# A change to a kernel

A Trainium2 kernel in Tile for eight cores. Each change is traced through the code before it is run; then its result is given, and at the end why.

## The inputs

From the reference program:

~~~python
kernel_name = 'mk_hybrid_d1_jaxref_r8_8d0e67'
~~~

The reference program's inputs, by name, type and shape, before any split over the cores:

~~~text
L0_attn_a_x: bfloat16 [1, 2048, 256]
L0_attn_a_Wq: bfloat16 [256, 256]
L0_attn_a_Wk: bfloat16 [64, 256]
L0_attn_a_Wv: bfloat16 [64, 256]
L0_attn_a_Wo: bfloat16 [256, 256]
L0_attn_a_bo: bfloat16 [256]
L0_attn_a_q_norm_w: bfloat16 [16]
L0_attn_a_k_norm_w: bfloat16 [16]
L0_attn_b_Wa: bfloat16 [256, 256]
L0_attn_b_Wx: bfloat16 [256, 256]
L0_attn_b_ba: bfloat16 [256]
L0_attn_b_bx: bfloat16 [256]
L0_attn_b_Lam: bfloat16 [256]
L0_ffn_gate_weight: bfloat16 [64, 256]
L0_ffn_Wg: bfloat16 [64, 176, 256]
L0_ffn_Wu: bfloat16 [64, 176, 256]
L0_ffn_Wd: bfloat16 [64, 256, 176]
L0_ffn_Sg: bfloat16 [352, 256]
L0_ffn_Su: bfloat16 [352, 256]
L0_ffn_Sd: bfloat16 [256, 352]
~~~

## The kernel

This version passes the check below. Parts that the changes do not touch are left out, as marked.

~~~python
import numpy as np
from concourse import mybir, bass
from concourse.kernels.custom_comms.mesh import tile_mesh_alltoall_device, tile_mesh_allgather_device
F32 = mybir.dt.float32
F16 = mybir.dt.float16
BF = mybir.dt.bfloat16
I16 = mybir.dt.int16
U32 = mybir.dt.uint32
AF = mybir.ActivationFunctionType
ALU = mybir.AluOpType
AX = mybir.AxisListType
ALL = [list(range(8))]
BIG = 30000.0
CHUNKS = ((0, 1), (1, 1), (2, 2), (4, 2), (6, 2))
def input_shard_spec():
    gh = ("core_b", "hbm")
    abh = ("core_a", "core_b", "hbm")
    return {
        "L0_attn_a_Wq": (gh, None),
        "L0_attn_a_Wk": (gh, None),
        "L0_attn_a_Wv": (gh, None),
        "L0_ffn_Wg": (abh, None, None),
        "L0_ffn_Wu": (abh, None, None),
        "L0_ffn_Wd": (abh, None, None),
    }
def _bf(a):
    return np.ascontiguousarray(a).astype(mybir.dt.np(BF))
def _tables():
    T = 2048
# ... lines 30 to 34 left out
    for pid in range(8):
# ... lines 36 to 49 left out
        lt = np.tile((np.arange(8) < pid).astype(np.float32), (128, 1))
        rows.append(np.concatenate([cos[tk].reshape(128, -1), sin[tk].reshape(128, -1), cos[tq].reshape(128, -1), sin[tq].reshape(128, -1), lt, 1 - lt], axis=1))
        masks.append(mb.reshape(128, 256))
    return np.stack(rows).astype(np.float32), _bf(np.stack(masks))
def _consts():
    p = np.arange(128)
# ... lines 56 to 65 left out
    io = np.tile(np.repeat(np.concatenate([np.arange(16), np.arange(6)]), 8).astype(np.float32), (128, 1))
# ... lines 67 to 72 left out
    ebase = np.tile(eb, (128, 1))
    f = np.concatenate([np.repeat(tok.reshape(128, 16), 8, axis=1), io, dm, ebase, np.eye(128)], axis=1).astype(np.float32)
    return _bf(np.eye(128)), _bf(np.concatenate([tri, ones, sh1, sh2], axis=1)), f
def kernel(tc, ins, outs):
    nc = tc.nc
    V, A, G, PE = nc.vector, nc.scalar, nc.gpsimd, nc.tensor
# ... lines 79 to 89 left out
    ENG = mybir.EngineType
    st = contextlib.ExitStack()
    with st:
        cp = st.enter_context(tc.tile_pool(name="cp", bufs=1))
        wn = st.enter_context(tc.tile_pool(name="wn", bufs=1))
        wp = st.enter_context(tc.tile_pool(name="wp", bufs=2))
        dr = st.enter_context(tc.tile_pool(name="dr", bufs=1, space=bass.MemoryType.DRAM))
        s = pid // 4
        x3 = x[0].rearrange("(j r i two) c -> two r i j c", r=2, i=64, two=2)
        xsb = cp.tile([128, 16, 256], BF, name="xsb")
        xsv = xsb[:].rearrange("p (j r) c -> p r j c", r=2)
        wqkv = cp.tile([96, 256], BF, name="wqkv")
        idb = cp.tile([128, 128], BF, name="idb")
# ... lines 103 to 106 left out
        for r in range(2):
            nc.sync.dma_start(out=xsv[0:64, r], in_=x3[bass.ds(par[1 - r], 1), r].rearrange("o i j c -> (o i) j c"))
            nc.scalar.dma_start(out=xsv[64:128, r], in_=x3[bass.ds(par[r], 1), r].rearrange("o i j c -> (o i) j c"))
        nc.gpsimd.dma_start(out=idb[:], in_=t_eye[:, :])
        tb = cp.tile([128, 400], F32, name="tb")
        nc.gpsimd.dma_start(out=tb[:], in_=t_core[bass.ds(pid, 1)].rearrange("o p c -> (o p) c"))
        nw = cp.tile([128, 32], BF, name="nw")
        nc.gpsimd.dma_start(out=nw[:, 0:16], in_=ins["L0_attn_a_q_norm_w"].rearrange("(o c) -> o c", o=1).broadcast_to([128, 16]))
        nc.gpsimd.dma_start(out=nw[:, 16:32], in_=ins["L0_attn_a_k_norm_w"].rearrange("(o c) -> o c", o=1).broadcast_to([128, 16]))
        cb = cp.tile([128, 512], BF, name="cb")
        nc.gpsimd.dma_start(out=cb[:], in_=t_cb[:, :])
        mbT = cp.tile([128, 2, 128], BF, name="mbT")
        nc.gpsimd.dma_start(out=mbT[:].rearrange("p r c -> p (r c)"), in_=t_mask[bass.ds(pid, 1)].rearrange("o p c -> (o p) c"))
        cs = cp.tile([128, 520], F32, name="cs")
        xres = cp.tile([128, 2, 256], BF, name="xres")
        o = 0
        def cut(n):
            nonlocal o
            r = cs[:, o : o + n]
            o += n
            return r
        tok_f, io_f, dmk, amk, ebase, idf = cut(128), cut(176), cut(8), cut(16), cut(64), cut(128)
        tri, ones, sh1, sh2 = (cb[:, 128 * i : 128 * i + 128] for i in range(4))
# ... lines 130 to 132 left out
        eps = cp.tile([128, 4], F32, name="eps")
        G.memset(eps[:, 0:1], 1e-5)
        G.memset(eps[:, 1:2], 0.25)
        nid = cp.tile([128, 128], BF, name="nid")
        G.tensor_scalar(out=nid[:], in0=idb[:], scalar1=-4096.0, scalar2=None, op0=ALU.mult)
        nat = st.enter_context(tc.tile_pool(name="nat", bufs=1))
        ogn = nat.tile([128, 3, 2, 256], BF, name="ogn")
        gwn = nat.tile([64, 256], BF, name="gwn")
        sgn = nat.tile([88, 2, 4, 256], BF, name="sgn")
        sdn = nat.tile([128, 2, 352], BF, name="sdn")
        gun = nat.tile([88, 2, 8, 2, 256], BF, name="gun")
        dn = nat.tile([128, 8, 2, 176], BF, name="dn")
        vecs = wn.tile([128, 8], BF, name="vecs")
        bo = wn.tile([128, 256], BF, name="bo")
        guT = wn.tile([128, 8, 2, 2, 2, 88], BF, name="guT")
        dT = wn.tile([88, 8, 2, 256], BF, name="dT")
        sgT = wn.tile([128, 2, 2, 4, 88], BF, name="sgT")
        sdT = wn.tile([88, 4, 256], BF, name="sdT")
        oT = wn.tile([128, 3, 2, 256], BF, name="oT")
        gwT = wn.tile([128, 2, 2, 64], BF, name="gwT")
        gws = nat.tile([64, 2, 256], BF, name="gws")
        gwm = nat.tile([64, 1], F32, name="gwm")
        tokt = cp.tile([128, 128], F16, name="tokt")
        tokh = tokt[:].rearrange("p (t e) -> p t e", e=8)
        iot = cp.tile([128, 176], I16, name="iot")
        dmh = cp.tile([128, 8], F16, name="dmh")
        io16, io6 = (t.rearrange("p (a e) -> p a e", e=8) for t in (iot[:, 0:128], iot[:, 128:176]))
        def weight_loads():
# ... lines 161 to 173 left out
            nc.sync.dma_start(out=cs[:], in_=t_cf[:, :])
            nc.sync.dma_start(out=xres[:], in_=x[0].rearrange("(d p s) c -> d p s c", d=8, p=128)[bass.ds(pid, 1)].rearrange("o p s c -> (o p) s c"))
        jobs = []
        for i in range(3):
# ... lines 178 to 187 left out
        vf = cp.tile([128, 6], F32, name="vf")
        ysb = cp.tile([128, 8, 64], F32, name="ysb")
        t0 = cp.tile([128, 2], F32, name="lt0")
        t1 = cp.tile([128, 2], F32, name="lt1")
        with tc.tile_pool(name="ap", bufs=1) as ap, tc.tile_pool(name="as", bufs=2) as asb:
            KT = ap.tile([128, 16, 128], BF, name="KT")
            QT = ap.tile([128, 2, 8, 128], BF, name="QT")
            vv = ap.tile([128, 16, 33], BF, name="vv")
            with tc.tile_pool(name="psP", bufs=8, space=bass.MemoryType.PSUM) as psP:
                def pps():
                    return psP.tile([128, 512], F32, name="p", tag="p")
                pvz = ap.tile([128, 396], BF, name="pvz")
                G.memset(pvz[:], 0.0)
                G.memset(vv[:, :, 16:17], 1.0)
                kaug = ap.tile([128, 16, 64], BF, name="kaug")
                qaug = ap.tile([128, 8, 2, 2, 64], BF, name="qaug")
                G.memset(kaug[:, :, 48:64], 0.0)
                G.memset(qaug[:, :, :, :, 48:64].rearrange("p j a b c -> p (j a b) c"), 0.0)
                def tables(n, cos_, sin_, wofs, nm):
                    w = nw[:, wofs : wofs + 16].rearrange("p (u f) -> p u f", u=2).unsqueeze(1).to_broadcast([128, n, 2, 8])
                    r = []
                    for k, tr in ((0, cos_), (1, sin_)):
                        t = ap.tile([128, n, 16], F32, name=f"{nm}tab{k}")
                        G.tensor_tensor(out=t[:].rearrange("p n (u f) -> p n u f", u=2), in0=tr.unsqueeze(2).to_broadcast([128, n, 2, 8]), in1=w, op=ALU.mult)
                        r.append(t)
                    return r
                rt_q = tables(8, cosq, sinq, 0, "q")
                rt_k = tables(16, cosk, sink, 16, "k")
                wm = ap.tile([96, 2], F32, name="wm")
# ... lines 217 to 220 left out
                wh = ap.tile([96, 2, 256], BF, name="wh")
                V.tensor_scalar(out=wh[:, 0], in0=wqkv[:], scalar1=wm[:, 1:2], scalar2=None, op0=ALU.add)
                V.scalar_tensor_tensor(out=wh[:, 1], in0=wqkv[:], scalar=wm[:, 1:2], in1=wh[:, 0], op0=ALU.add, op1=ALU.subtract)
                wT = ap.tile([128, 2, 2, 96], BF, name="wT")
# ... lines 225 to 230 left out
                xT = ap.tile([128, 2, 8, 2, 128], BF, name="xT")
                for r in range(2):
                    for q2_ in range(2):
# ... lines 234 to 238 left out
                        for ck in range(2):
                            A.copy(xT[:, ck, 4 * q2_ : 4 * q2_ + 4, r, :], ptb[:, ck * 512 : ck * 512 + 512].rearrange("p (b c) -> p b c", b=4))
                pkv = pps()
                kvv = pkv[:].rearrange("p (b c) -> p b c", c=32)
# ... lines 243 to 256 left out
                q2 = ap.tile([128, 32, 16], F32, name="q2")
                A.activation(out=q2[:].rearrange("p h c -> p (h c)"), in_=pq[:], func=AF.Square)
                kv = ap.tile([128, 16, 32], F32, name="kv")
                A.copy(kv[:].rearrange("p b c -> p (b c)"), pkv[:])
                k2 = ap.tile([128, 16, 16], F32, name="k2")
                G.tensor_tensor(out=k2[:], in0=kv[:, :, 0:16], in1=kv[:, :, 0:16], op=ALU.mult)
                bst = ap.tile([128, 16, 6], F32, name="bst")
# ... lines 264 to 266 left out
                dm_ = ap.tile([128, 16], F32, name="dm_")
                va = ap.tile([128, 16], F32, name="va")
# ... lines 269 to 272 left out
                std = ap.tile([128, 16], F32, name="std")
                A.activation(out=std[:], in_=va[:], func=AF.Sqrt, scale=1.0 / 256)
                stb = ap.tile([128, 16], BF, name="stb")
# ... lines 276 to 280 left out
                sq = ap.tile([128, 48], F32, name="sq")
                rt = ap.tile([128, 48], F32, name="rt")
                den = ap.tile([128, 48], F32, name="den")
# ... lines 284 to 294 left out
                rstd = ap.tile([128, 16], F32, name="rstd")
                V.reciprocal(rstd[:], std[:])
                def rope(E_, src, n, h, cw, sw, rinv, dst, second, lo, nm):
                    bc = lambda t: t[:].unsqueeze(2).to_broadcast([128, n, h, 16])
                    sv = src.rearrange("p n (h c) -> p n h c", h=h)
                    t1 = ap.tile([128, n, h, 16], F32, name=nm + "t1")
                    t2 = ap.tile([128, n, h, 16], F32, name=nm + "t2")
                    ro = ap.tile([128, n, h, 16], F32, name=nm + "ro")
# ... lines 303 to 310 left out
                    E_.tensor_copy(hi, ro[:])
                    A.copy(sec, ro[:])
                    E_.tensor_tensor(out=low, in0=ro[:], in1=hi, op=ALU.subtract)
                kdst = lambda c: kaug[:, :, 16 * c : 16 * c + 16].unsqueeze(2)
# ... lines 315 to 317 left out
                vn = ap.tile([128, 16, 16], F32, name="vn")
# ... lines 319 to 324 left out
                def kts(k8, pool_tile):
                    ptb = pool_tile[:].bitcast(BF)
                    for i in range(8):
                        for g in range(2):
                            PE.transpose(ptb[64 * g : 64 * g + 64, i * 128 : i * 128 + 128], kaug[:, 8 * k8 + i], idb[:])
                    return lambda eng: eng(KT[:, 8 * k8 : 8 * k8 + 8].rearrange("p b c -> p (b c)"), ptb)
                def qts(hp):
                    ptb = pps()[:].bitcast(BF)
                    for j in range(8):
                        PE.transpose(ptb[:, j * 128 : j * 128 + 128], qaug[:, j, hp].rearrange("p b c -> p (b c)"), idb[:])
                    V.tensor_copy(QT[:, hp].rearrange("p b c -> p (b c)"), ptb)
                qts(0)
                kts(0, pps())(A.copy)
                qts(1)
            QTf = QT[:].rearrange("p h j c -> p h (j c)")
            with tc.tile_pool(name="psA", bufs=2, space=bass.MemoryType.PSUM) as psA, tc.tile_pool(name="psV", bufs=1, space=bass.MemoryType.PSUM) as psV, \
                    tc.tile_pool(name="psM", bufs=1, space=bass.MemoryType.PSUM) as psM, tc.manual_schedule(engines={ENG.PE, ENG.Activation, ENG.DVE}):
                pv = [psV.tile([128, 396], F32, name=f"pv{i}") for i in range(3)]
# ... lines 343 to 353 left out
                NS = len(strips)
                sS, sT, sP = {}, {}, {}
                def do_qk(i):
                    b, hp, nh, c0, w = strips[i]
                    stl = psA.tile([128, 2, 512], F32, name="st", tag="st")
                    diag = c0 == 64 * b
                    ovs = [stl[:, g, 0 : nh * w].rearrange("p (h c) -> p h c", h=nh) for g in range(2)]
                    for g in range(2):
                        PE.matmul(ovs[g], lhsT=KT[64 * g : 64 * g + 64, b], rhs=QTf[64 * g : 64 * g + 64, hp : hp + nh, c0 : c0 + w], start=True, stop=not diag)
                    if diag:
                        for g in range(2):
                            PE.matmul(ovs[g][:, :, 0:64], lhsT=mbT[64 * g : 64 * g + 64, b % 2, :],
                                      rhs=idb[64 * g : 64 * g + 64, 64 * g : 64 * g + 64].unsqueeze(1).to_broadcast([64, nh, 64]), start=False, stop=True)
                    sS[i] = stl
                def do_tanh(i):
                    w = strips[i][2] * strips[i][4]
                    tt = asb.tile([128, 2, 512], F32, name="tt", tag="tt", bufs=3)
                    A.activation(out=tt[:, :, 0:w], in_=sS.pop(i)[:, :, 0:w], func=AF.Tanh, scale=1.0 / 200)
                    sT[i] = tt
                def do_exp(i):
                    w = strips[i][2] * strips[i][4]
                    pp = asb.tile([128, 1024], F32, name="pp", tag="pp", bufs=4)
                    A.activation(out=pp[:, 0 : 2 * w].rearrange("p (k c) -> p k c", k=2), in_=sT.pop(i)[:, :, 0:w], func=AF.Exp, scale=50.0)
                    pl = asb.tile([128, 1024], BF, name="pl", tag="pl", bufs=3)
                    hv = pp[:].bitcast(BF).rearrange("p (c two) -> p c two", two=2)[:, :, 1]
                    V.tensor_tensor(out=pl[:, 0 : 2 * w], in0=pp[:, 0 : 2 * w], in1=hv[:, 0 : 2 * w], op=ALU.subtract)
                    sP[i] = (hv, pl)
                def do_pv(i):
# ... lines 382 to 384 left out
                    for g in range(2):
                        for hh in range(nh):
                            c = c0
                            while c < c0 + w:
                                n = min(c - c % 128 + 128, c0 + w) - c
                                tiles.append((n, c % 128, c // 128, 2 * (hp + hh) + g, (g * nh + hh) * w + c - c0))
                                c += n
                    for n, r0, j, h, q in sorted(tiles, key=lambda t: t[:2]):
                        ov = pvv[j // 3][r0 : r0 + n, j % 3, h]
                        PE.matmul(ov, lhsT=hv[:, q : q + n], rhs=vv[:, b], start=False, stop=False, skip_group_check=True)
                        PE.matmul(ov[:, 0:17], lhsT=pl[:, q : q + n], rhs=vv[:, b, 0:17], start=False, stop=False, skip_group_check=True)
                def finalise(k):
                    j0, nj_ = 3 * k, (3, 3, 2)[k]
                    pj = pv[k][:, 0 : nj_ * 132].rearrange("p (a c) -> p a c", c=33)
                    rc = asb.tile([128, 12], F32, name="rc", tag="rc")
                    yl = asb.tile([128, 12, 16], F32, name="yl", tag="yl")
                    m = nj_ * 4
                    V.reciprocal(rc[:, 0:m], pj[:, :, 16])
                    V.tensor_copy(yl[:, 0:m], pj[:, :, 17:33])
                    V.tensor_tensor(out=yl[:, 0:m], in0=pj[:, :, 0:16], in1=yl[:, 0:m], op=ALU.add)
                    V.tensor_tensor(out=ysb[:, j0 : j0 + nj_].rearrange("p j (h c) -> p (j h) c", h=4), in0=yl[:, 0:m], in1=rc[:, 0:m].unsqueeze(2).to_broadcast([128, m, 16]), op=ALU.mult)
                def do_job(k):
                    items, npart, dst = jobs[k]
                    ptb = psM.tile([128, 512], F32, name="m", tag="m")[:].bitcast(BF)
                    c = 0
                    for a_ in items:
                        n = a_.shape[0]
                        PE.transpose(ptb[0:npart, c : c + n], a_, idb[0:n, 0:n])
                        c += n
                    return lambda: V.tensor_copy(dst, ptb[0:npart, 0:c])
                do_qk(0)
                do_tanh(0)
# ... lines 417 to 421 left out
                for i in range(NS):
# ... lines 423 to 448 left out
                    if i == 20:
                        kt1 = kts(1, psM.tile([128, 512], F32, name="m", tag="m"))
# ... lines 451 to 453 left out
                        nj += 1
                    if i >= 1:
                        do_pv(i - 1)
                do_pv(NS - 1)
                finalise(2)
                A.activation(out=t0[:], in_=t0[:], func=AF.Ln, bias=1.0)
                A.activation(out=eps[:, 2:3], in_=t0[:, 0:1], func=AF.Sqrt, scale=0.0)
                V.tensor_tensor(out=t0[:], in0=t0[:], in1=t1[:], op=ALU.add)
                V.tensor_scalar(out=t0[:], in0=t0[:], scalar1=-4.0, scalar2=None, op0=ALU.mult)
                V.tensor_scalar(out=vf[:, 0:4], in0=vf[:, 0:4], scalar1=0.5, scalar2=None, op0=ALU.mult)
                assert nj == len(jobs) and evac is None
        psX = st.enter_context(tc.tile_pool(name="psX", bufs=8, space=bass.MemoryType.PSUM))
        st.enter_context(tc.manual_schedule(engines={ENG.PE, ENG.Activation, ENG.DVE}))
        def xps():
            return psX.tile([128, 512], F32, name="x", tag="x")
        yin = cp.tile([128, 2, 256], F32, name="yin")
        tile_mesh_alltoall_device(tc, yin[:].rearrange("p s (g f) -> p (s g) f", g=4), ysb[:], replica_groups=ALL)
        FL = "p a b -> p (a b)"
        one1 = ones[0:1, 0:128]
        px = [xps() for _ in range(2)]
        po = [xps() for _ in range(2)]
        for oc in range(2):
            ocs = slice(oc * 128, oc * 128 + 128)
            PE.matmul(px[oc][:, 0:256].rearrange("p (s c) -> p s c", s=2), lhsT=bo[0:1, ocs], rhs=one1.unsqueeze(1).to_broadcast([1, 2, 128]), start=True, stop=False)
            for s_ in range(2):
                PE.matmul(px[oc][:, s_ * 128 : s_ * 128 + 128], lhsT=xres[:, s_, ocs], rhs=idb[:], start=False, stop=False)
        for s_ in range(2):
            PE.matmul(po[s_][:, 0:256], lhsT=one1, rhs=bo[0:1, :], start=True, stop=False)
            PE.matmul(po[s_][:, 0:256], lhsT=idb[:], rhs=xres[:, s_], start=False, stop=False)
        y2 = (wp.tile([128, 2, 2, 128], BF, name="yh"), wp.tile([128, 2, 2, 128], BF, name="yl_"))
        for ck in range(2):
            pt = xps()
            for s_ in range(2):
                PE.transpose(pt[:, s_ * 128 : s_ * 128 + 128], yin[:, s_, ck * 128 : ck * 128 + 128], idf)
            pv2 = pt[:, 0:256].rearrange("p (s c) -> p s c", s=2)
            A.copy(y2[0][:, ck], pv2)
            V.tensor_tensor(out=y2[1][:, ck], in0=pv2, in1=y2[0][:, ck], op=ALU.subtract)
        x1T = (cp.tile([128, 2, 2, 128], BF, name="x1Th"), cp.tile([128, 2, 2, 128], BF, name="x1Tl"))
        x1 = cp.tile([128, 2, 256], F32, name="x1")
        for ck, h, oc in ((0, 0, 0), (0, 0, 1), (0, 1, 0), (0, 1, 1), (1, 0, 0), (1, 1, 0), (1, 0, 1), (1, 1, 1)):
            PE.matmul(px[oc][:, 0:256], lhsT=oT[:, 0, ck, oc * 128 : oc * 128 + 128], rhs=y2[h][:, ck].rearrange("p s c -> p (s c)"), start=False, stop=(ck + h == 2))
        def po_mm(s_):
            for ck in range(2):
                for h in range(2):
                    PE.matmul(po[s_][:, 0:256], lhsT=y2[h][:, ck, s_], rhs=oT[:, 0, ck], start=False, stop=(ck + h == 2))
        po_mm(0)
        for oc in range(2):
            pv2 = px[oc][:, 0:256].rearrange("p (s c) -> p s c", s=2)
            A.copy(x1T[0][:, oc], pv2)
            V.tensor_tensor(out=x1T[1][:, oc], in0=pv2, in1=x1T[0][:, oc], op=ALU.subtract)
        class Norm:
            def __init__(self, xi, pool, nm, out, rout):
                self.xi, self.out, self.r = xi, out, rout
                self.bs = pool.tile([128, 6], F32, name=nm + "bs")
                self.m2 = pool.tile([128, 2], F32, name=nm + "mv")
            def stats(self):
                V.bn_stats(out=self.bs[:], in_=self.xi)
                V.bn_aggr(out=self.m2[:], in_=self.bs[:])
                A.activation(out=self.r, in_=self.m2[:, 1:2], func=AF.Sqrt, bias=eps[:, 0:1])
            def apply(self):
                V.reciprocal(self.r, self.r)
                V.tensor_scalar(out=self.out, in0=self.xi, scalar1=self.m2[:, 0:1], scalar2=self.r, op0=ALU.subtract, op1=ALU.mult)
        def moe(xi, gT, natural, precise, L, mp, sink, mid):
            rdt = F32 if precise else BF
            W = 2 if precise else 1
            pg = xps()
            for s_ in range(2):
                n = 0
# ... lines 522 to 525 left out
            xl = mp.tile([128, 2, 256], F32, name=L + "xl")
            rs = mp.tile([128, 2], F32, name=L + "rs")
            nrm = [Norm(xi[:, s_], mp, f"{L}n{s_}", xl[:, s_], rs[:, s_ : s_ + 1]) for s_ in range(2)]
            natural()
            lgp = pg[:, 0:128].rearrange("p (s g e) -> p s g e", s=2, g=8)
            gm = mp.tile([128, 2, 8], F32, name=L + "gm")
            g8 = mp.tile([128, 2, 8], F32, name=L + "g8")
            gk = mp.tile([128, 2, 8], F32, name=L + "gk")
            ml = mp.tile([128, 2, 8, 8], F32, name=L + "ml")
            t8 = mp.tile([128, 2, 8], F32, name=L + "t8")
            mks = mp.tile([128, 8, 24], BF, name=L + "mks")
# ... lines 537 to 546 left out
            ms = mp.tile([128, 8, 8], BF, name=L + "ms")
            G.tensor_copy(ms[:], mks[:, :, 16:24])
            lg = mp.tile([128, 2, 64], F32, name=L + "lg")
            A.copy(lg[:].rearrange("p s e -> p (s e)"), pg[:, 0:128])
            for n_ in nrm:
                n_.stats()
            for n_ in nrm:
                n_.apply()
            xr = xl
            if not precise:
                xr = mp.tile([128, 2, 256], BF, name=L + "xr")
                A.copy(xr[:], xl[:])
            mE = mp.tile([128, 8, 24], BF, name=L + "mE")
            mA = mp.tile([128, 8, 64], BF, name=L + "mA")
            xd = dr.tile([2048, 256], rdt, name=L + "xd")
            with tc.collective(replica_groups=ALL, shared_outs=[mE[:], mA[:], xd[:]], sems=3) as cc:
                r0, r1, r2 = cc.sems
                i0 = cc.remote_dma_broadcast_einops(mE[:], mks[:], remote_sem=r0, rearrange="R p S f -> S p R f")
                i1 = cc.remote_dma_broadcast_einops(mA[:], ms[:].rearrange("p d e -> p (d e)"), remote_sem=r1, repeat="R p f -> S p R f")
                i2 = cc.remote_dma_broadcast_einops(xd[:].rearrange("(R p s) c -> p R (s c)", p=128, s=2), xr[:].rearrange("p s c -> p (s c)"), remote_sem=r2, repeat="R p f -> S p R f")
                cc.wait_inc(r0, i0, acquire=[mE[:]])
                cc.wait_inc(r1, i1, acquire=[mA[:]])
                cc.wait_inc(r2, i2, acquire=[xd[:]])
            xs = [mp.tile([128, 2, 256], BF, name=f"{L}xs{h}") for h in range(W)]
            hs = mp.tile([88, 4, 256], F32, name=L + "hs")
            hsh = [mp.tile([88, 4, 256], BF, name=f"{L}hsh{h}") for h in range(W)]
            acc = mp.tile([128, 2, 256], F32, name=L + "acc")
            sps = {}
            def sh_rows():
                pt = xps()
                pvx = pt[:] if precise else pt[:].bitcast(BF)[:, 0:512]
                for ck in range(2):
                    for s_ in range(2):
                        c = (ck * 2 + s_) * 128
                        PE.transpose(pvx[:, c : c + 128], xr[:, s_, ck * 128 : ck * 128 + 128], idf if precise else idb[:])
                A.copy(xs[0][:].rearrange(FL), pvx)
                sps["x"] = pvx
            def sh_rows_lo():
                pvx = sps.pop("x")
                if precise:
                    V.tensor_tensor(out=xs[1][:].rearrange(FL), in0=pvx, in1=xs[0][:].rearrange(FL), op=ALU.subtract)
            def sh_up(k):
                sps[k] = xps()
                for i in range(2):
                    n = 0
                    for ck in range(2):
                        for t in xs:
                            PE.matmul(sps[k][0:88, i * 256 : i * 256 + 256], lhsT=sgT[:, ck, i, k], rhs=t[:, ck], start=(n == 0), stop=(n == 2 * W - 1))
                            n += 1
                A.activation(out=hs[:, k], in_=sps[k][0:88, 0:256], func=AF.Silu)
            def sh_mul(k):
                p = sps.pop(k)
                if precise:
                    V.tensor_tensor(out=hs[:, k], in0=p[0:88, 256:512], in1=hs[:, k], op=ALU.mult)
                    A.copy(hsh[0][:, k], hs[:, k])
                else:
                    V.tensor_tensor(out=hsh[0][:, k], in0=p[0:88, 256:512], in1=hs[:, k], op=ALU.mult)
            def sh_lo(k):
                if precise:
                    V.tensor_tensor(out=hsh[1][:, k], in0=hs[:, k], in1=hsh[0][:, k], op=ALU.subtract)
            def sh_down(s_):
                pso = xps()
                n = 0
                for k in range(4):
                    for t in hsh:
                        PE.matmul(pso[:, 0:256], lhsT=t[:, k, s_ * 128 : s_ * 128 + 128], rhs=sdT[:, k], start=(n == 0), stop=(n == 4 * W - 1))
                        n += 1
                V.tensor_tensor(out=acc[:, s_], in0=pso[:, 0:256], in1=xi[:, s_], op=ALU.add)
            pp_ = xps()
            pos = pp_[:, 0:144].rearrange("p (s d e) -> p s d e", s=2, d=9)
            msE = mE[:, :, 16:24]
            PE.matmul(pos[:, :, 0:8], lhsT=tri, rhs=msE.unsqueeze(1).to_broadcast([128, 2, 8, 8]), start=True, stop=False, skip_group_check=True)
            for d in range(8):
                PE.matmul(pos[:, :, d + 1 : 9], lhsT=ones, rhs=msE[:, d].unsqueeze(1).unsqueeze(1).to_broadcast([128, 2, 8 - d, 8]), start=False, stop=False, skip_group_check=True)
            PE.matmul(pos[:, 1, 0:8], lhsT=idb[:], rhs=mE[:, :, 0:8], start=False, stop=False, skip_group_check=True)
            PE.matmul(pos[:, 0, 0:8], lhsT=nid[:], rhs=mE[:, :, 0:8], start=False, stop=False, skip_group_check=True)
            PE.matmul(pos[:, 1, 0:8], lhsT=nid[:], rhs=mE[:, :, 8:16], start=False, stop=True, skip_group_check=True)
            sh_rows()
            c1 = mp.tile([128, 8], F32, name=L + "c1")
            w_ = mp.tile([128, 2, 8, 8], F32, name=L + "w_")
            la = mp.tile([128, 2, 8, 8], F32, name=L + "la")
            z_ = mp.tile([128, 2, 8, 8], F32, name=L + "z_")
            V.tensor_scalar(out=c1[:], in0=pos[:, 0, 8], scalar1=-4097.0, scalar2=None, op0=ALU.add)
            V.tensor_scalar(out=w_[:], in0=pos[:, :, 0:8], scalar1=4096.0, scalar2=None, op0=ALU.add)
            V.tensor_tensor(out=la[:], in0=pos[:, :, 0:8], in1=c1[:].unsqueeze(1).unsqueeze(1).to_broadcast([128, 2, 8, 8]), op=ALU.is_equal)
            V.scalar_tensor_tensor(out=z_[:], in0=w_[:], scalar=95.0, in1=w_[:], op0=ALU.is_ge, op1=ALU.add)
            V.tensor_scalar(out=la[:], in0=la[:], scalar1=-16384.0, scalar2=16479.0, op0=ALU.mult, op1=ALU.add)
            ci = mp.tile([128, 16, 8], I16, name=L + "ci")
            ai = mp.tile([128, 16, 8], I16, name=L + "ai")
            bi = mp.tile([128, 16, 8], I16, name=L + "bi")
            V.tensor_tensor(out=ci[:], in0=z_[:].rearrange("p s d e -> p (s d) e"), in1=la[:].rearrange("p s d e -> p (s d) e"), op=ALU.min)
            V.tensor_scalar(out=bi[:], in0=ci[:], scalar1=4, scalar2=None, op0=ALU.logical_shift_right)
            V.tensor_scalar(out=ai[:], in0=ci[:], scalar1=15, scalar2=None, op0=ALU.bitwise_and)
            oA = mp.tile([128, 16, 16, 8], F16, name=L + "oA")
            oB = mp.tile([128, 16, 6, 8], F16, name=L + "oB")
            V.tensor_tensor(out=oB[:], in0=bi[:].unsqueeze(2).to_broadcast([128, 16, 6, 8]), in1=io6.unsqueeze(1).to_broadcast([128, 16, 6, 8]), op=ALU.is_equal)
            V.tensor_tensor(out=oA[:, 0:8], in0=ai[:, 0:8].unsqueeze(2).to_broadcast([128, 8, 16, 8]), in1=io16.unsqueeze(1).to_broadcast([128, 8, 16, 8]), op=ALU.is_equal)
            V.tensor_tensor(out=oB[:], in0=oB[:], in1=tokh.unsqueeze(2).to_broadcast([128, 16, 6, 8]), op=ALU.mult)
            V.tensor_tensor(out=oA[:, 8:16], in0=ai[:, 8:16].unsqueeze(2).to_broadcast([128, 8, 16, 8]), in1=io16.unsqueeze(1).to_broadcast([128, 8, 16, 8]), op=ALU.is_equal)
            sh_rows_lo()
            pi = xps()
            for t in range(16):
                PE.matmul(pi[:, 0:48], lhsT=oA[:, t].rearrange("p a e -> p (a e)"), rhs=oB[:, t].rearrange("p b e -> p (b e)"), start=(t == 0), stop=(t == 15))
            im = mp.tile([128, 6, 8], F32, name=L + "im")
            V.tensor_tensor(out=im[:], in0=pi[:, 0:48].rearrange("p (b e) -> p b e", e=8), in1=dmk.unsqueeze(1).to_broadcast([128, 6, 8]), op=ALU.mult)
            ir = mp.tile([128, 6], F32, name=L + "ir")
            V.tensor_reduce(out=ir[:], in_=im[:], axis=AX.X, op=ALU.add)
            iq = mp.tile([128, 6, 16], F16, name=L + "iq")
            V.tensor_tensor(out=iq[:], in0=ir[:].unsqueeze(2).to_broadcast([128, 6, 16]), in1=amk.unsqueeze(1).to_broadcast([128, 6, 16]), op=ALU.mult)
            pz = xps()
            PE.matmul(pz[0:96, 0:8], lhsT=iq[:].rearrange("p b a -> p (b a)"), rhs=dmh[:], start=True, stop=True)
            ix = mp.tile([96, 8], U32, name=L + "ix")
            V.tensor_copy(ix[:], pz[0:96, 0:8])
            xg = [mp.tile([96, 256], rdt, name=f"{L}xg{e}") for e in range(8)]
            for e in range(8):
                nc.gpsimd.indirect_dma_start(out=xg[e][:], out_offset=None, in_=xd[:], in_offset=bass.IndirectOffsetOnAxis(ap=ix[:, e : e + 1], axis=0))
            for k in range(2):
                sh_up(k)
            for k in range(2):
                sh_mul(k)
                sh_lo(k)
            od = dr.tile([6144, 256], rdt, name=L + "od")
            xeT = [mp.tile([128, 8, 2, 96], BF, name=f"{L}xe{h}") for h in range(W)]
            def rows(e):
                pt = xps()
                pvx = pt[:, 0:192] if precise else pt[:].bitcast(BF)[:, 0:192]
                for ck in range(2):
                    PE.transpose(pvx[:, ck * 96 : ck * 96 + 96], xg[e][:, ck * 128 : ck * 128 + 128], (idf if precise else idb[:])[0:96, 0:96])
                A.copy(xeT[0][:, e].rearrange(FL), pvx)
                if precise:
                    V.tensor_tensor(out=xeT[1][:, e].rearrange(FL), in0=pvx, in1=xeT[0][:, e].rearrange(FL), op=ALU.subtract)
            def up(e):
                pgu = xps()
                for i in range(2):
                    for k in range(2):
# ... lines 682 to 687 left out
                hf = wp.tile([88, 192], F32, name=L + "hf", tag="hf", bufs=3)
                A.activation(out=hf[:], in_=pgu[0:88, 0:192], func=AF.Silu)
                hh = wp.tile([88, 192], BF, name=L + "hh", tag="hh", bufs=3)
                if not precise:
                    V.tensor_tensor(out=hh[:], in0=pgu[0:88, 192:384], in1=hf[:], op=ALU.mult)
                    return [hh]
                hl = wp.tile([88, 192], BF, name=L + "hl", tag="hl", bufs=3)
                V.tensor_tensor(out=hf[:], in0=pgu[0:88, 192:384], in1=hf[:], op=ALU.mult)
                V.tensor_copy(hh[:], hf[:])
                V.tensor_tensor(out=hl[:], in0=hf[:], in1=hh[:], op=ALU.subtract)
                return [hh, hl]
            with tc.collective(replica_groups=ALL, shared_outs=[od[:]], sems=len(CHUNKS)) as cc:
                incs = []
# ... lines 701 to 703 left out
                for ch, (e0, ne) in enumerate(CHUNKS):
                    oe = mp.tile([96, ne, 256], rdt, name=f"{L}oe{ch}")
                    for e in range(e0, e0 + ne):
                        if e < 6:
                            rows(e + 2)
                        if e < 7:
                            hts[e + 1] = up(e + 1)
                        pd = xps()
                        n = 0
                        for k in range(2):
                            for t in hts[e]:
                                PE.matmul(pd[0:96, 0:256], lhsT=t[:, k * 96 : k * 96 + 96], rhs=dT[:, e, k], start=(n == 0), stop=(n == 2 * W - 1))
                                n += 1
                        A.copy(oe[:, e - e0], pd[0:96, 0:256])
                    odv = od[768 * e0 : 768 * (e0 + ne)].rearrange("(R e p) c -> p R e c", R=8, e=ne)
                    incs.append(cc.remote_dma_broadcast_einops(odv, oe[:], remote_sem=cc.sems[ch], repeat="R p e c -> S p R e c"))
                for ch, (e0, ne) in enumerate(CHUNKS):
                    cc.wait_inc(cc.sems[ch], incs[ch], acquire=[od[768 * e0 : 768 * (e0 + ne)]])
            cm = mp.tile([128, 8, 64], BF, name=L + "cm")
            V.tensor_tensor(out=cm[:], in0=mA[:], in1=ltd.unsqueeze(2).to_broadcast([128, 8, 64]), op=ALU.mult)
            for k in range(2, 4):
                sh_up(k)
            pc = xps()
            PE.matmul(pc[:, 0:64], lhsT=tri, rhs=ms[:].rearrange("p d e -> p (d e)"), start=True, stop=False)
            for d in range(8):
                PE.matmul(pc[:, 0:64], lhsT=ones, rhs=cm[:, d], start=False, stop=(d == 7))
            sh_lo(0)
            sh_lo(1)
            for k in range(2, 4):
                sh_mul(k)
                sh_lo(k)
            sh_down(0)
            sh_down(1)
            pr = mp.tile([128, 2, 64], F32, name=L + "pr")
            V.tensor_copy(pr[:, 0], pc[:, 0:64])
            V.tensor_tensor(out=pr[:, 1].rearrange("p (d e) -> p d e", d=8), in0=pc[:, 0:64].rearrange("p (d e) -> p d e", d=8), in1=mks[:, :, 0:8], op=ALU.add)
            V.tensor_scalar(out=pr[:], in0=pr[:], scalar1=95.0, scalar2=None, op0=ALU.min)
            V.tensor_tensor(out=pr[:], in0=pr[:], in1=ebase.unsqueeze(1).to_broadcast([128, 2, 64]), op=ALU.add)
            V.tensor_tensor(out=pr[:].rearrange("p s (d e) -> p s d e", d=8), in0=pr[:].rearrange("p s (d e) -> p s d e", d=8), in1=mkv, op=ALU.mult)
            r8 = mp.tile([128, 2, 8], F32, name=L + "r8")
            for s_ in range(2):
                V.max(out=r8[:, s_], in_=pr[:, s_])
            rw = mp.tile([128, 2, 6], U32, name=L + "rw")
            V.tensor_scalar(out=rw[:], in0=r8[:, :, 0:6], scalar1=-1.0, scalar2=None, op0=ALU.add)
            nm_ = mp.tile([128, 2], F32, name=L + "nm")
            V.scalar_tensor_tensor(out=nm_[:], in0=g8[:, :, 0], scalar=-1.0, in1=rs[:], op0=ALU.mult, op1=ALU.mult)
            ex = mp.tile([128, 2, 64], F32, name=L + "ex")
            es = mp.tile([128, 2], F32, name=L + "es")
# ... lines 752 to 754 left out
            oh = mp.tile([128, 2, 6, 64], F32, name=L + "oh")
            wk = mp.tile([128, 2, 6], F32, name=L + "wk")
# ... lines 757 to 763 left out
            for s_ in range(2):
                for k in range(6):
                    cgs[s_, k] = mp.tile([128, 256], rdt, name=f"{L}cg{k}{s_}")
                    nc.gpsimd.indirect_dma_start(out=cgs[s_, k][:], out_offset=None, in_=od[:], in_offset=bass.IndirectOffsetOnAxis(ap=rw[:, s_, k : k + 1], axis=0))
            for s_ in range(2):
                for k in range(6):
# ... lines 770 to 773 left out
        x2t = cp.tile([128, 2, 256], F32, name="x2t")
        x3t = cp.tile([128, 2, 256], F32, name="x3t")
        x4 = cp.tile([128, 2, 256], BF, name="x4")
        lp = st.enter_context(tc.tile_pool(name="lr", bufs=1))
        xl = lp.tile([128, 2, 256], F32, name="Lxl")
        rs = lp.tile([128, 2], F32, name="Lrs")
        xTf = lp.tile([128, 2, 128, 2], F32, name="LxTf")
        x2T = lp.tile([128, 2, 128, 2], F32, name="x2T")
        xTs = (lp.tile([128, 2, 2, 128], BF, name="LxTh"), lp.tile([128, 2, 2, 128], BF, name="LxTl"))
        TM = "p a b c -> p a (b c)"
        nrm = [Norm(x2t[:, s_], lp, f"L{s_}", xl[:, s_], rs[:, s_ : s_ + 1]) for s_ in range(2)]
        pgl = []
        def lr_raw(s_):
            pt = xps()
            for ck in range(2):
                PE.transpose(pt[:, ck * 128 : ck * 128 + 128], x2t[:, s_, ck * 128 : ck * 128 + 128], idf)
            A.copy(x2T[:, :, :, s_], pt[:, 0:256].rearrange("p (a b) -> p a b", a=2))
        def lr_rows(s_):
            pt = xps()
            for ck in range(2):
                PE.transpose(pt[:, ck * 128 : ck * 128 + 128], xl[:, s_, ck * 128 : ck * 128 + 128], idf)
            pv2 = pt[:, 0:256].rearrange("p (a b) -> p a b", a=2)
            A.copy(xTs[0][:, :, s_], pv2)
            V.tensor_tensor(out=xTs[1][:, :, s_], in0=pv2, in1=xTs[0][:, :, s_], op=ALU.subtract)
            A.copy(xTf[:, :, :, s_], pv2)
        def lr_gate(s_):
            if not pgl:
                pgl.extend(xps() for _ in range(4))
            for oc in range(2):
                for i in range(2):
                    n = 0
                    for ck in range(2):
                        for t in xTs:
                            PE.matmul(pgl[oc * 2 + i][:, s_ * 128 : s_ * 128 + 128], lhsT=oT[:, 1 + i, ck, oc * 128 : oc * 128 + 128], rhs=t[:, ck, s_], start=(n == 0), stop=(n == 3))
                            n += 1
        mid = [nrm[0].stats, nrm[0].apply, lambda: lr_rows(0), lambda: lr_raw(0), lambda: lr_gate(0)]
        def natural1():
            po_mm(1)
            for s_ in range(2):
                A.copy(x1[:, s_], po[s_][:, 0:256])
        with tc.tile_pool(name="m1", bufs=1) as mp:
            moe(x1, [lambda ck, s_, t=t: t[:, ck, s_] for t in x1T], natural1, True, "A", mp, x2t, mid)
        x3T = (cp.tile([128, 2, 256], BF, name="x3Th"), cp.tile([128, 2, 256], BF, name="x3Tl"))
        nrm[1].stats()
        A.activation(out=eps[:, 3:4], in_=eps[:, 0:1], func=AF.Tanh)
# ... lines 819 to 822 left out
        ga = lp.tile([128, 2, 2, 256], F32, name="ga")
        aa = lp.tile([128, 2, 256], F32, name="aa")
        a2 = lp.tile([128, 2, 256], F32, name="a2")
        uu = lp.tile([128, 2, 256], F32, name="uu")
        ha = lp.tile([128, 4, 256], F32, name="ha")
        z = lp.tile([128, 256], F32, name="zz")
        G.memset(z[:], 0.0)
        def tanh_gate(oc, i):
            A.activation(out=ga[:, oc, i].rearrange("p (b c) -> p c b", c=2), in_=pgl[oc * 2 + i][:, 0:256].rearrange("p (c b) -> p c b", c=2), func=AF.Tanh, scale=0.5, bias=vf[:, 2 * i + oc : 2 * i + oc + 1])
        for oc in range(2):
            tanh_gate(oc, 0)
# ... lines 834 to 845 left out
        sd = lp.tile([128, 4], F32, name="sd")
        V.tensor_copy(sd[:], ha[:, :, 255])
        sr = lp.tile([128, 8, 4], F32, name="sr")
        tile_mesh_allgather_device(tc, sr[:], sd[:], "R p f -> S p R f", replica_groups=ALL)
        V.tensor_tensor(out=ha[:, 2:4], in0=ha[:, 2:4], in1=x2T[:].rearrange(TM), op=ALU.add)
        sm = lp.tile([128, 4, 8], F32, name="sm")
# ... lines 852 to 854 left out
        cr = lp.tile([128, 2, 8], F32, name="cr")
        x3f = lp.tile([128, 2, 256], F32, name="x3f")
        for oc in range(2):
            V.tensor_tensor_scan(out=cr[:, oc], data0=sm[:, oc], data1=sm[:, 2 + oc], initial=0.0, op0=ALU.mult, op1=ALU.add)
        for oc in range(2):
            V.scalar_tensor_tensor(out=x3f[:, oc], in0=ha[:, oc], scalar=cr[:, oc, 7:8], in1=ha[:, 2 + oc], op0=ALU.mult, op1=ALU.add)
            A.copy(x3T[0][:, oc], x3f[:, oc])
        for oc in range(2):
            V.tensor_tensor(out=x3T[1][:, oc], in0=x3f[:, oc], in1=x3T[0][:, oc], op=ALU.subtract)
        def natural2():
            for s_ in range(2):
                pt = xps()
                for ck in range(2):
                    PE.transpose(pt[:, ck * 128 : ck * 128 + 128], x3f[:, ck].rearrange("p (b c) -> p b c", c=2)[:, :, s_], idf)
                A.copy(x3t[:, s_], pt[:, 0:256])
        with tc.tile_pool(name="m2", bufs=1) as mp:
            moe(x3t, [lambda ck, s_, t=t: t[:, ck].rearrange("p (b c) -> p b c", c=2)[:, :, s_] for t in x3T], natural2, False, "B", mp, x4, [])
        fin = [cp.tile([128, 8, 256], BF, name=f"fin{s_}") for s_ in range(2)]
        ov = out[0].rearrange("(R p s) c -> s p R c", p=128, s=2)
        with tc.collective(replica_groups=ALL, shared_outs=[f[:] for f in fin], sems=2) as cc:
            fi = [cc.remote_dma_broadcast_einops(fin[s_][:], x4[:, s_], remote_sem=cc.sems[s_], repeat="R p f -> S p R f") for s_ in range(2)]
            for s_ in range(2):
                cc.wait_inc(cc.sems[s_], fi[s_], acquire=[fin[s_][:]])
        for s_ in range(2):
            nc.sync.dma_start(out=ov[s_][:, 0:4], in_=fin[s_][:, 0:4])
            nc.scalar.dma_start(out=ov[s_][:, 4:8], in_=fin[s_][:, 4:8])
~~~

## The check

Each version is built for the chip and then run in the instruction-level simulator with its race detector on. The run must end, and the outputs must be finite and agree with the reference within bounds. A version can fail by a data race, a semaphore race, a deadlock, NaN or inf, wrong values, a read of memory that it has not written, or a refusal by the build. The simulator fills memory that was never written with NaN and refuses most reads of bytes that still belong to an earlier tile. Tile gives a tile its slot at its first write; tiles of one tag take their slots in the order in which the code first writes them, while other ready work may be reordered; a deadlock over slots is found when the kernel is built. The race detector takes semaphore waits and drains, with what follows from them, as order. Queue order serves between TensorE's matmuls and transposes, except in the row-tile case below; on another engine it does not order a compute instruction's write after an earlier compute instruction's read, whatever the distance. It also counts as data races, when nothing orders them, two engines on one PSUM bank and 32-partition quadrant, reads included; two matmuls from different row tiles of one tiling mode into one bank and quadrant; and two Pool instructions in which different Q7 cores both read or both write the same 16 partitions, the cores being counted from each operand's start partition. A wait on an engine's compute instruction covers its earlier compute instructions. Most reads of SBUF or PSUM bytes last written under another tensor's name are refused, padding included.

## Change 1, to the kernel above

~~~diff
--- before.py
+++ after.py
@@ -462,16 +462,19 @@
                 V.tensor_scalar(out=t0[:], in0=t0[:], scalar1=-4.0, scalar2=None, op0=ALU.mult)
                 V.tensor_scalar(out=vf[:, 0:4], in0=vf[:, 0:4], scalar1=0.5, scalar2=None, op0=ALU.mult)
                 assert nj == len(jobs) and evac is None
-        psX = st.enter_context(tc.tile_pool(name="psX", bufs=8, space=bass.MemoryType.PSUM))
+        psX = st.enter_context(tc.tile_pool(name="psX", bufs=4, space=bass.MemoryType.PSUM))
+        psS = st.enter_context(tc.tile_pool(name="psS", bufs=4, space=bass.MemoryType.PSUM))
         st.enter_context(tc.manual_schedule(engines={ENG.PE, ENG.Activation, ENG.DVE}))
         def xps():
             return psX.tile([128, 512], F32, name="x", tag="x")
+        def sps_():
+            return psS.tile([128, 512], F32, name="s", tag="s")
         yin = cp.tile([128, 2, 256], F32, name="yin")
         tile_mesh_alltoall_device(tc, yin[:].rearrange("p s (g f) -> p (s g) f", g=4), ysb[:], replica_groups=ALL)
         FL = "p a b -> p (a b)"
         one1 = ones[0:1, 0:128]
-        px = [xps() for _ in range(2)]
-        po = [xps() for _ in range(2)]
+        px = [sps_() for _ in range(2)]
+        po = [sps_() for _ in range(2)]
         for oc in range(2):
             ocs = slice(oc * 128, oc * 128 + 128)
             PE.matmul(px[oc][:, 0:256].rearrange("p (s c) -> p s c", s=2), lhsT=bo[0:1, ocs], rhs=one1.unsqueeze(1).to_broadcast([1, 2, 128]), start=True, stop=False)
@@ -555,18 +558,21 @@
             xr = xl
             if not precise:
                 xr = mp.tile([128, 2, 256], BF, name=L + "xr")
-                A.copy(xr[:], xl[:])
+                for s_ in range(2):
+                    A.copy(xr[:, s_], xl[:, s_])
             mE = mp.tile([128, 8, 24], BF, name=L + "mE")
             mA = mp.tile([128, 8, 64], BF, name=L + "mA")
             xd = dr.tile([2048, 256], rdt, name=L + "xd")
-            with tc.collective(replica_groups=ALL, shared_outs=[mE[:], mA[:], xd[:]], sems=3) as cc:
-                r0, r1, r2 = cc.sems
+            with tc.collective(replica_groups=ALL, shared_outs=[mE[:], mA[:], xd[:]], sems=4) as cc:
+                r0, r1, *r2 = cc.sems
                 i0 = cc.remote_dma_broadcast_einops(mE[:], mks[:], remote_sem=r0, rearrange="R p S f -> S p R f")
                 i1 = cc.remote_dma_broadcast_einops(mA[:], ms[:].rearrange("p d e -> p (d e)"), remote_sem=r1, repeat="R p f -> S p R f")
-                i2 = cc.remote_dma_broadcast_einops(xd[:].rearrange("(R p s) c -> p R (s c)", p=128, s=2), xr[:].rearrange("p s c -> p (s c)"), remote_sem=r2, repeat="R p f -> S p R f")
+                xdv = xd[:].rearrange("(R p s) c -> s p R c", p=128, s=2)
+                i2 = [cc.remote_dma_broadcast_einops(xdv[s_], xr[:, s_], remote_sem=r2[s_], repeat="R p f -> S p R f") for s_ in range(2)]
                 cc.wait_inc(r0, i0, acquire=[mE[:]])
                 cc.wait_inc(r1, i1, acquire=[mA[:]])
-                cc.wait_inc(r2, i2, acquire=[xd[:]])
+                for s_ in range(2):
+                    cc.wait_inc(r2[s_], i2[s_], acquire=[xdv[s_]])
             xs = [mp.tile([128, 2, 256], BF, name=f"{L}xs{h}") for h in range(W)]
             hs = mp.tile([88, 4, 256], F32, name=L + "hs")
             hsh = [mp.tile([88, 4, 256], BF, name=f"{L}hsh{h}") for h in range(W)]
@@ -586,7 +592,7 @@
                 if precise:
                     V.tensor_tensor(out=xs[1][:].rearrange(FL), in0=pvx, in1=xs[0][:].rearrange(FL), op=ALU.subtract)
             def sh_up(k):
-                sps[k] = xps()
+                sps[k] = sps_()
                 for i in range(2):
                     n = 0
                     for ck in range(2):
@@ -637,13 +643,14 @@
             V.tensor_tensor(out=ci[:], in0=z_[:].rearrange("p s d e -> p (s d) e"), in1=la[:].rearrange("p s d e -> p (s d) e"), op=ALU.min)
             V.tensor_scalar(out=bi[:], in0=ci[:], scalar1=4, scalar2=None, op0=ALU.logical_shift_right)
             V.tensor_scalar(out=ai[:], in0=ci[:], scalar1=15, scalar2=None, op0=ALU.bitwise_and)
+            sh_rows_lo()
             oA = mp.tile([128, 16, 16, 8], F16, name=L + "oA")
             oB = mp.tile([128, 16, 6, 8], F16, name=L + "oB")
             V.tensor_tensor(out=oB[:], in0=bi[:].unsqueeze(2).to_broadcast([128, 16, 6, 8]), in1=io6.unsqueeze(1).to_broadcast([128, 16, 6, 8]), op=ALU.is_equal)
             V.tensor_tensor(out=oA[:, 0:8], in0=ai[:, 0:8].unsqueeze(2).to_broadcast([128, 8, 16, 8]), in1=io16.unsqueeze(1).to_broadcast([128, 8, 16, 8]), op=ALU.is_equal)
             V.tensor_tensor(out=oB[:], in0=oB[:], in1=tokh.unsqueeze(2).to_broadcast([128, 16, 6, 8]), op=ALU.mult)
             V.tensor_tensor(out=oA[:, 8:16], in0=ai[:, 8:16].unsqueeze(2).to_broadcast([128, 8, 16, 8]), in1=io16.unsqueeze(1).to_broadcast([128, 8, 16, 8]), op=ALU.is_equal)
-            sh_rows_lo()
+            sh_up(0)
             pi = xps()
             for t in range(16):
                 PE.matmul(pi[:, 0:48], lhsT=oA[:, t].rearrange("p a e -> p (a e)"), rhs=oB[:, t].rearrange("p b e -> p (b e)"), start=(t == 0), stop=(t == 15))
@@ -660,11 +667,8 @@
             xg = [mp.tile([96, 256], rdt, name=f"{L}xg{e}") for e in range(8)]
             for e in range(8):
                 nc.gpsimd.indirect_dma_start(out=xg[e][:], out_offset=None, in_=xd[:], in_offset=bass.IndirectOffsetOnAxis(ap=ix[:, e : e + 1], axis=0))
-            for k in range(2):
+            for k in range(1, 3):
                 sh_up(k)
-            for k in range(2):
-                sh_mul(k)
-                sh_lo(k)
             od = dr.tile([6144, 256], rdt, name=L + "od")
             xeT = [mp.tile([128, 8, 2, 96], BF, name=f"{L}xe{h}") for h in range(W)]
             def rows(e):
@@ -721,15 +725,12 @@
                     cc.wait_inc(cc.sems[ch], incs[ch], acquire=[od[768 * e0 : 768 * (e0 + ne)]])
             cm = mp.tile([128, 8, 64], BF, name=L + "cm")
             V.tensor_tensor(out=cm[:], in0=mA[:], in1=ltd.unsqueeze(2).to_broadcast([128, 8, 64]), op=ALU.mult)
-            for k in range(2, 4):
-                sh_up(k)
+            sh_up(3)
             pc = xps()
             PE.matmul(pc[:, 0:64], lhsT=tri, rhs=ms[:].rearrange("p d e -> p (d e)"), start=True, stop=False)
             for d in range(8):
                 PE.matmul(pc[:, 0:64], lhsT=ones, rhs=cm[:, d], start=False, stop=(d == 7))
-            sh_lo(0)
-            sh_lo(1)
-            for k in range(2, 4):
+            for k in range(4):
                 sh_mul(k)
                 sh_lo(k)
             sh_down(0)
@@ -798,7 +799,7 @@
             A.copy(xTf[:, :, :, s_], pv2)
         def lr_gate(s_):
             if not pgl:
-                pgl.extend(xps() for _ in range(4))
+                pgl.extend(sps_() for _ in range(4))
             for oc in range(2):
                 for i in range(2):
                     n = 0
~~~

### Trace

1. Hunks in order.
 - Pools: `psX` goes from 8 to 4 banks and `psS` gets 4; `sps_()` makes tag "s". `px` and `po` move to "s".
 - `xr`: one ACT copy becomes two halves (moe B only).
 - First collective: 3 semaphores become 4, and the `xd` broadcast becomes two over `xdv[s_]`, with two acquires.
 - `sh_up`: its bank comes from "s".
 - `sh_rows_lo()` moves ahead of the one-hots; `sh_up(0)` goes before `pi`.
 - `sh_up(1)` and `sh_up(2)` follow the gathers; the early `sh_mul`/`sh_lo` for k=0,1 go.
 - After the experts: `sh_up(3)`, then mul and lo for k=0..3.
 - `pgl`: four banks from "s".

2. Bank space. Each tile is `[128, 512]` F32, 2048 bytes a partition, one bank. 4 + 4 = 8 banks, and the Trainium skill's PSUM page gives 8 banks of 2 KiB. The earlier pools psP, psA, psV and psM belong to `with` blocks that close before `psX` opens. The space is exactly filled and fits.

3. Tag "s" slots by hand. First writes: px[0]→0, px[1]→1, po[0]→2, po[1]→3. Does moe A's `sh_up(0)` get slot 0? The last readers of px[0] are `A.copy(x1T[0][:, oc], pv2)` and the DVE subtract, both before moe. For `sh_up(3)`, po[1] is written by `po_mm(1)` and read by `A.copy(x1[:, s_], po[s_][:, 0:256])` in `natural1`, called early in moe. Thus `sh_up(0..3)` take slots 0, 1, 2, 3, all held until `sh_mul(0..3)`. That is four live in four slots, with no fifth request between: the next is `pgl`.

4. `pgl` is created in `lr_gate(0)`, the last entry of `mid`. Where moe runs `mid` is left out (around lines 770 to 773). Its first entry reads `x2t[:, 0]`, moe A's sink, so it can only sensibly follow the accumulation, after `sh_down`, which needs all the `sh_mul`. Slots 0..3 are then free. moe B's `sh_up(0)` needs pgl[0] back; the gate activations read pgl and feed `ha` and the scan, which come before moe B. No later code holds a slot that an earlier request needs.

5. Tag "x" with four slots: can a request need a release lying later in program order? PE, ACT and DVE are scheduled manually, so this could be a deadlock.
 - Opening: two `pt`, each evacuated at once; then `pg`.
 - moe B: `pg` plus two `pt` of `natural2`, three live. `pg`'s printed final read, `A.copy(lg...)`, comes before `pp_`.
 - `pp_`, then the `sh_rows` tile: two live; both are read out before `pi`, since `sh_rows_lo` now precedes it. Then `pi`, and `pz` after `im` has read `pi`.
 - Expert loop, e=3 as a middle trip: `rows(5)` makes a bank and reads it, `up(4)` likewise, `pd` likewise. Each is consumed in the call that made it, so the fourth-previous tile has always been read. At e=7 only `pd` is made.
 - Tail: `pc` stays live across two `pso`, three live, and `pr` reads it afterwards. `lr_raw` and `lr_rows` take one each.
 The largest printed count is three. The left-out lines 701 to 703 must prepare experts 0 and 1 through the same self-consuming helpers.

6. Operands of the early `sh_up(0)`. It reads `xs[0]`, written by ACT in `sh_rows`, and in the precise case `xs[1]`, written by `V.tensor_tensor(out=xs[1]...)` in `sh_rows_lo`. Both are traced before `sh_up(0)`. With `precise` false only the pop remains and `xs` has one entry. `hs[:, k]` is written by Silu only after both 256-column groups of that bank. The second group's `start` clears the bank's bits but not its data, and the first group is finished by then. ACT and PE on that bank are ordered by the tracked dependency.

7. Removed early muls: does anything read `hsh` before the new place? Only `sh_down` reads it, after the loop over four. In the precise case `sh_mul(k)` multiplies bank columns 256:512 into `hs[:, k]` in place, `A.copy` rounds to `hsh[0]`, and `sh_lo(k)` subtracts. Each k happens once. The removed extra `sh_lo(0)` and `sh_lo(1)` rewrote equal values. `sps.pop(k)` meets keys 0, 1, 2, 3, all set. The dictionary `sps` and the function `sps_` are separate names.

8. Collective shapes. `xd` is [2048, 256], 2048 = 8·128·2. `(R p s) c -> s p R c` gives [2, 128, 8, 256], so `xdv[s_]` is [128, 8, 256] and row R·256 + 2p + s. The old form `p R (s c)` put the same elements in the same rows. The source `xr[:, s_]` is [128, 256] under `R p f -> S p R f`, the shape `fin[s_][:]` takes. A DRAM destination with R in second place is also what `odv` has. Runs are 1024 bytes (F32) or 512 (BF), contiguous.

9. Semaphores. `r0, r1, *r2 = cc.sems` leaves two in `r2`. `i2[0]` goes with `r2[0]` and `i2[1]` with `r2[1]`, and each is waited for on its own semaphore. The Trainium skill's DMA page warns that two DMAs in flight on one semaphore can fill each other's count; here each has its own. Five are requested for the expert collective, so four is no unusual number.

10. Is the gather ordered after both halves? The indirect DMA has `in_=xd[:]`, the whole tensor. It overlaps both acquired patterns, even rows and odd rows, whose union is all 2048 rows. A tracker taking the interleaved patterns as overlapping would only add order. The halves share no byte, so the two writes do not race. The remaining uncertainty is a strided `acquire`; the printed ones on `od` are row slices.

11. `xr` halves. For B, `A.copy(xr[:, s_], xl[:, s_])` covers s=0 and 1, both after `apply`, and each broadcast reads one half. `sh_rows` reads both through the same tile. In A `xr` is `xl`, whose halves are the two Norm outputs. No byte is left unwritten.

12. Engines: PE still writes PSUM only, and ACT and DVE read it. No Pool access to PSUM is added. SBUF does not grow.

13. Forecast: no fault found. The riskiest new access is the gather of `xd[:]` after two strided acquires; the pair `cc.wait_inc(r2[s_], i2[s_], acquire=[xdv[s_]])` for s=0,1 closes it. The four simultaneous `sh_up` banks fit tag "s" exactly. A pass is expected.

Verdict before the run: it passes the check (chance of passing: 88 in 100).

### Result

The version passed the check.

## Why change 1 passed

A near version read memory that it had not written, or went out of bounds:

~~~text
concourse.bass_interp.WorkerFailure: Worker process crashed during simulation: 1 (exit code 1), 2 (exit code 1), 3 (exit code 1), 4 (exit code 1), 5 (exit code 1), 6 (exit code 1), 7 (exit code 1), 8 (exit code 1)
Worker 1 raised RuntimeError: Attempt to read data for sbuf tensor Ahsh0_1969 (id: 249) accessed memory that's potentially conflicting with
- kt2_406 (line 301, id: 67)
- kro_407 (line 302, id: 68)
~~~

From that version to this one:

~~~diff
--- before.py
+++ after.py
@@ -731,6 +731,4 @@
             for d in range(8):
                 PE.matmul(pc[:, 0:64], lhsT=ones, rhs=cm[:, d], start=False, stop=(d == 7))
-            sh_lo(0)
-            sh_lo(1)
             for k in range(4):
                 sh_mul(k)
~~~

The easiest place to break is the order inside the shared-expert tail. `sh_mul(k)` first writes `hsh[0][:, k]` with `A.copy(hsh[0][:, k], hs[:, k])`, and the precise `sh_lo(k)` then reads it through `in1=hsh[0][:, k]`. The passing kernel did this early for k=0 and 1, so its later extra `sh_lo(0)` and `sh_lo(1)` only recomputed the same values. Change 1 removes that early loop, and `for k in range(4):` with `sh_mul(k)` before `sh_lo(k)` becomes the first writer. The two extra calls therefore had to go as well.

The near version kept them ahead of the loop. They read `hsh[0]` columns that nothing had written under that name. The message names `Ahsh0` (moe "A", h=0) and bytes still belonging to the earlier tiles `kt2` and `kro`; the rule that such a read is refused comes from the check, and the differing lines are exactly those two calls. On a chip the later `sh_lo` would rewrite `hsh[1]` before `sh_down`, so the early garbage would likely be overwritten; not run.

The bank split also holds: `sh_up(0..3)` keep four "s" banks until `sh_mul`, and each of the four `sh_mul` frees one before `pgl` asks.

The trace in hindsight. The forecast was right. Step 7 came nearest, following `sh_mul(k)` before `sh_lo(k)` for each k, but it did not see the real risk.

Step 7 is false in "Only `sh_down` reads it": the precise `sh_lo(k)` also reads `hsh[0][:, k]`, as that step's own later sentence implies. Its "rewrote equal values" is true of the passing kernel only; with the early loop gone the same two calls read unwritten bytes, so the removal was necessary.

Step 5 gives "since `sh_rows_lo` now precedes it"; that call stood directly before `pi` already.

The pass settles step 10's doubt on strided acquires for the simulator. Steps 4 and 5 rested partly on left-out lines (where `mid` runs, the start of the expert loop, part of the gate).

To carry over. When a change moves the first write of a buffer later, list every remaining reader of it, including calls that were redundant before, and check that each now comes after that write.
